# A change to a kernel

A Trainium2 kernel in raw Bass. Each change is traced through the code before it is run; then its result is given, and at the end why.

## The inputs

From the reference program:

~~~python
kernel_name = 'mk_adj_preln_d4_adj_r2_c3cbf2'
~~~

The reference program's inputs, by name, type and shape:

~~~text
x: float32 [64, 128, 256]
adj: float32 [128, 128]
L0_gnn_Wq: float32 [256, 256]
L0_gnn_Wk: float32 [256, 256]
L0_gnn_Wv: float32 [256, 256]
L1_gnn_W: float32 [256, 256]
L1_gnn_a: float32 [512, 1]
L1_gnn_beta: float32 [1]
L2_gnn_weight: float32 [256, 256]
L2_gnn_bias: float32 [256]
L3_gnn_Wq: float32 [256, 256]
L3_gnn_bq: float32 [256]
L3_gnn_Wk: float32 [256, 256]
L3_gnn_bk: float32 [256]
L3_gnn_Wv: float32 [256, 256]
L3_gnn_bv: float32 [256]
L3_gnn_Wo: float32 [256, 256]
L3_gnn_bo: float32 [256]
~~~

## The kernel

This version passes the check below. Parts that the changes do not touch are left out, as marked.

~~~python
from contextlib import ExitStack
import numpy as np
import concourse.bass as bass
from concourse import mybir
F32 = mybir.dt.float32
F32R = mybir.dt.float32r
ALU = mybir.AluOpType
ACT = mybir.ActivationFunctionType
AX_X = mybir.AxisListType.X
def gnn_stack_kernel(nc, x, adj, w):
    GRAPHS, N, D = x.shape
    PAIRS = GRAPHS // 2
    C = D // 128
# ... lines 14 to 21 left out
    with ExitStack() as ctx:
        def sb(name, shape, dt=F32):
            return ctx.enter_context(nc.sbuf_tensor(name, shape, dt))
        def sem(name):
            return ctx.enter_context(nc.semaphore(name))
        banks = ctx.enter_context(nc.psum_tensor("bank", [128, 8, 512], F32))
        bank = [banks[:, i, :] for i in range(8)]
# ... lines 29 to 31 left out
        m_qk = [sb(f"m_qk{k}", [128, C, D], F32R) for k in range(2)]
        wv0T = [sb(f"wv0T{k}", [128, C, D], F32R) for k in range(2)]
        w1 = sb("w1", [128, C, D + 2])
# ... lines 35 to 78 left out
        valb = [sb(f"val{b}", [128, 2, D + 2]) for b in range(4)]
        val = valb[0]
# ... lines 81 to 109 left out
        def since(n):
            return max(n, 0) if isinstance(n, int) else n
# ... lines 112 to 137 left out
        def transposes(pe_ps, src=xn):
            for c in range(C):
                for g in range(2):
                    ins = nc.tensor.transpose(pe_ps[:, c * 2 * N + g * N:c * 2 * N + (g + 1) * N],
                                              src[:, g, c * 128:(c + 1) * 128], ident[:, :])
            return ins
        hT_high = hTs[0][:, :, :, :].rearrange("p c g n -> p (c g n)")
        hT_low = hTs[1][:, :, :, :].rearrange("p c g n -> p (c g n)")
        hT_flat = hT[:, :, :, :].rearrange("p c g n -> p (c g n)")
        hTs_of = [hTs, yTs[0]]
        hT_of = [hT, hT2]
        def flat(tile):
            return tile[:, :, :, :].rearrange("p c g n -> p (c g n)")
        x_first, x_second, x_third, x_loaded = sem("l0_x_first"), sem("l0_x_second"), sem("l0_x_third"), sem("l0_x_loaded")
        xn_ready, tr_done, hT_ready = sem("l0_xn_ready"), sem("l0_tr_done"), sem("l0_hT_ready")
        t_done, tT_ready, v_done, v_ready = sem("l0_t_done"), sem("l0_tT_ready"), sem("l0_v_done"), sem("l0_v_ready")
        rel_done, relm_ready, rt_done = sem("l0_rel_done"), sem("l0_relm_ready"), sem("l0_rt_done")
        n2_ready, rn_ready = sem("l0_norm2_ready"), sem("l0_rnorm_ready")
        high_ready, low_ready = sem("l0_high_ready"), sem("l0_low_ready")
        stats_ready, rstd_ready = sem("l0_stats_ready"), sem("l0_rstd_ready")
        out_done, x_done, dstep = sem("l0_out_done"), sem("l0_x_done"), sem("l0_dve_step")
        l0_x_done, l0_xn_ready = x_done, xn_ready
        w_high, v_high, relm_high, relm_low = sem("l0_w_high"), sem("l0_v_high"), sem("l0_relm_high"), sem("l0_relm_low")
# ... lines 161 to 167 stand in the diff
        c_high, wv_low, consts_ready, nadjT_ready = sem("c_high"), sem("c_wv_low"), sem("c_consts_ready"), sem("c_nadjT_ready")
        w1T_ready, deg_step, deg_root, adjn_ready = sem("c_w1T_ready"), sem("c_deg_step"), sem("c_deg_root"), sem("c_adjn_ready")
        FIRST = 4
        MM, WV = bank[7], bank[6]
        W1, WA, AT = MM, MM, WV
        raw = [sb(f"raw{k}", [128, C, D]) for k in range(5)]
        wq0, wk0, wv0, w1T = (sb(name, [128, C, D]) for name in ("wq0", "wk0", "wv0", "w1T"))
        a12 = sb("a12", [128, 2, C])
        deg = sb("deg", [128, 6])
        adjn = sb("adjn", [128, N])
        def chunks(weight):
            return weight.rearrange("(c p) n -> p c n", p=128)
        def as_chunks(ps):
            return ps[:, :].rearrange("p (c n) -> p c n", c=C)
        l1_stats_ready, l1_rstd_ready, l1_shift_ready = sem("l1_stats_ready"), sem("l1_rstd_ready"), sem("l1_shift_ready")
        l1_xn_ready, l1_tr_done, l1_hT_ready, l1_step = sem("l1_xn_ready"), sem("l1_tr_done"), sem("l1_hT_ready"), sem("l1_dve_step")
        l1_even_step, l1_even_stats, l1_even_root = sem("l1_even_step"), sem("l1_even_stats"), sem("l1_even_root")
# ... lines 185 to 193 left out
        def relu_norm(act, p, b, dst, shift_ready, done=0):
            act.wait_ge(shift_ready, p + 1 - done)
            for g in range(2):
                ins = nc.scalar.activation(dst[:, g, :], x_of(p, g), ACT.Relu, bias=shift[:, b, g:g + 1],
# ... lines 198 to 231 left out
        def normalise_early(act, q):
            act.wait_ge(l2_two_shift, q // 4 + 1)
            if q < 2:
                act.wait_ge(l1_tr_done, PAIRS - 1 + q)
            else:
                act.wait_ge(l2_yt_done, q - 1)
            for g in range(2):
                ins = nc.scalar.activation(xnb[q % 2][:, g, :], x_of(q, g), ACT.Relu, bias=shift_two[:, 2 * q + g:2 * q + g + 1],
                                           scale=rstd_two[:, 2 * q + g:2 * q + g + 1])
            ins.then_inc(l2_xn_ready, 1)
        def gathered_high(act, p, b):
            act.wait_ge(l2_yt_done, p + 1)
            act.wait_ge(l2_out_done, since(p - 1))
            nc.scalar.copy(yT_high[b], bank[b][:, :]).then_inc(l2_high_ready, 1)
        def gathered_low(dve, p, b):
            dve.wait_ge(l2_high_ready, p + 1)
            nc.vector.tensor_tensor(yT_low[b], bank[b][:, :], yT_high[b].bitcast(F32), ALU.subtract).then_inc(l2_yt_ready, 1)
        def update_two(dve, p, b):
            dve.wait_ge(l2_out_done, p + 1)
            dve.wait_ge(l2_bias_done, p + 1)
            nc.vector.tensor_tensor(x_pair(p), bank[2 + b][:, :].rearrange("p (g d) -> p g d", g=2), x_pair(p),
# ... lines 253 to 261 left out
        def sums_odd(act, i):
            act.wait_ge(l0_x_done, 2 * i + 2)
            act.wait_ge(l1_odd_squares, since(i))
            for g in range(2):
                ins = nc.scalar.activation(odd_terms[:, g, :], x_of(2 * i + 1, g), ACT.Identity, scale=-1.0 / (16 * D),
                                           accum_out=mean_odd[:, bass.ds(2 * i + g, 1)])
            ins.then_inc(l1_odd_sums, 1)
# ... lines 269 to 281 left out
        def centre_first(pool, p, turned, freed):
# ... lines 283 to 291 left out
            ins.then_inc(l1_xn_ready, 1)
# ... lines 293 to 316 left out
            return ins
        def node_product(ps_g, weight, g):
            for c in range(C):
                ins = nc.tensor.matmul(ps_g, hT[:, c, g, :], weight[:, c, :], start=(c == 0), stop=(c == C - 1))
            return ins
        PARTS = ((0, 0), (0, 1), (1, 0))
        def split_product(ps, lhsT, rhs):
            terms = [(a, b, c) for c in range(C) for a, b in PARTS]
            for n, (a, b, c) in enumerate(terms):
                ins = nc.tensor.matmul(ps, lhsT(a, c), rhs(b, c), start=(n == 0), stop=(n == len(terms) - 1))
            return ins
        def node_split_product(ps_g, weight, g, parts=hTs):
            return split_product(ps_g, lambda k, c: parts[k][:, c, g, :], lambda k, c: weight[k][:, c, :])
        def feature_product(ps, weight, parts=hTs):
            for m in range(C):
                ins = split_product(ps[:, m * 2 * N:(m + 1) * 2 * N],
                                    lambda k, c: weight[k][:, c, m * 128:(m + 1) * 128],
                                    lambda k, c: parts[k][:, c, :, :].rearrange("p g n -> p (g n)"))
            return ins
        HT, TT, VV, RR, RT, OO = bank[0:6]
        AP = OO
        plain = wide[:, 0, 0:3, :].rearrange("p i n -> p (i n)")
        l0_v_ready, l0_relm_low, l0_out_done = v_ready, relm_low, out_done
        def relation_outputs(p):
            nc.tensor.wait_ge(l0_x_done, since(p))
            nc.tensor.wait_ge(l0_v_ready, p + 1)
            nc.tensor.wait_ge(l0_relm_low, p + 1)
            for g in range(2):
                for n, (a, b) in enumerate(PARTS):
                    ins = nc.tensor.matmul(bank[5][:, g * D:(g + 1) * D], rels[a][:, g, :], vals[b][:, g, :],
                                           start=(n == 0), stop=(n == len(PARTS) - 1))
            ins.then_inc(l0_out_done, 1)
        with nc.Block() as block:
            @block.sync
            def _(sp):
                sp.dma_start(wq0[:, :, :], chunks(w["L0_gnn_Wq"])).then_inc(qk_loaded, 16)
                sp.dma_start(xs[:, 2:4, :], x[2:4, :, :].rearrange("g n d -> n g d")).then_inc(x_second, 16)
                sp.dma_start(wv0[:, :, :], chunks(w["L0_gnn_Wv"])).then_inc(wv_loaded, 16)
                sp.dma_start(adj_sb[:, :], adj).then_inc(adj_loaded, 16)
                sp.dma_start(w1[:, :, 0:D], chunks(w["L1_gnn_W"])).then_inc(w1_loaded, 16)
                with nc.allow_non_contiguous_dma("columns of small vectors"):
                    sp.dma_start(a12[:, :, :].rearrange("p k c -> p (k c)"),
# ... lines 359 to 367 left out
            def _(pe):
                def turn(p, b):
                    pe.wait_ge(xn_ready, p + 1)
                    pe.wait_ge(hT_ready, since(p))
                    transposes(HT, xnb[b]).then_inc(tr_done, 1)
# ... lines 373 to 378 left out
                def t_product(p, b):
                    pe.wait_ge(low_ready, p + 1)
                    feature_product(TT, m_qk, hTs_of[b]).then_inc(t_done, 1)
# ... lines 382 to 386 left out
                def relation(p, b):
                    pe.wait_ge(tT_ready, p + 1)
                    pe.wait_ge(hT_ready, p + 1)
                    pe.wait_ge(relm_ready, since(p))
                    for g in range(2):
                        for c in range(C):
                            ins = nc.tensor.matmul(RR[:, g * N:(g + 1) * N], tT[:, c, g, :], hT_of[b][:, c, g, :],
                                                   start=(c == 0), stop=(c == C - 1))
                    ins.then_inc(rel_done, 1)
                def turn_weight(ps, src):
                    for c in range(C):
                        for e in range(C):
                            ins = nc.tensor.transpose(ps[:, c * D + e * 128:c * D + (e + 1) * 128],
                                                      src[:, e, c * 128:(c + 1) * 128], ident[:, :])
                    ins.then_inc(turned, 1)
                def project_a():
                    pe.wait_ge(w1T_ready, 1)
                    for c in range(C):
                        for f in range(C):
                            ins = nc.tensor.matmul(WA[:, 2 * c:2 * c + 2], w1T[:, f, c * 128:(c + 1) * 128],
                                                   a12[:, :, f], start=(f == 0), stop=(f == C - 1))
                    ins.then_inc(wa_done, 1)
                pe.wait_ge(c_plain, 1)
# ... lines 410 to 425 stand in the diff
                nc.tensor.transpose(AP[:, 0:N], adj_sb[:, :], ident[:, :]).then_inc(plain_adjT_done, 1)
                pe.wait_ge(wv_low, 1)
                values(0, 0)
                relation(0, 0)
                pe.wait_ge(w1_loaded, 32)
                turn_weight(W1, w1)
                def step(p, b):
                    t_product(p, b)
                    turn(p + 1, 1 - b)
                    turn_relation(p - 1, 1 - b)
                    values(p, b)
                    relation(p, b)
                    relation_outputs(p - 1)
                step(1, 1)
                pe.wait_ge(adjn_ready, 1)
                nc.tensor.transpose(AT[:, 0:N], adjn[:, :], ident[:, :]).then_inc(adjT_done, 1)
                step(2, 0)
                project_a()
                for p in range(3, 7):
                    step(p, p % 2)
                with pe.Fori(3, PAIRS // 2 - 1) as j:
                    step(2 * j + 1, 1)
                    step(2 * j + 2, 0)
# ... lines 449 to 459 stand in the diff
                    act.wait_ge(tr_done, p + 1)
                    act.wait_ge(v_done, since(p - 1))
                    nc.scalar.activation(flat(hTs_of[b][0]), HT[:, :], ACT.Relu).then_inc(high_ready, 1)
                def relu_T(p, b):
                    act.wait_ge(low_ready, p + 1)
                    act.wait_ge(rel_done, since(p - 1))
                    nc.scalar.activation(flat(hT_of[b]), HT[:, :], ACT.Relu).then_inc(hT_ready, 1)
                def copy_t(p):
                    act.wait_ge(t_done, p + 1)
                    nc.scalar.copy(tT[:, :, :, :].rearrange("p c g n -> p (c g n)"), TT[:, :]).then_inc(tT_ready, 1)
                def copy_v(p):
                    act.wait_ge(v_done, p + 1)
                    act.wait_ge(out_done, since(p))
                    nc.scalar.copy(vals[0][:, :, :], VV[:, :].rearrange("p (g n) -> p g n", g=2)).then_inc(v_high, 1)
                def relation_high(p):
                    act.wait_ge(rt_done, p + 1)
                    act.wait_ge(out_done, since(p))
                    nc.scalar.copy(rels[0][:, :, :], RT[:, 0:2 * N].rearrange("p (g n) -> p g n", g=2)).then_inc(relm_high, 1)
                def squares(p, b):
                    act.wait_ge(relm_ready, p + 1)
                    act.wait_ge(rn_ready, since(p))
                    for g in range(2):
                        ins = nc.scalar.activation(relsq[:, g, :], relm[b][:, g, :], ACT.Square, accum_out=norm2[:, g:g + 1])
                    ins.then_inc(n2_ready, 1)
                def weight_high(k):
                    act.wait_ge(raw_loaded[k], 16)
                    nc.scalar.copy((w2, wq3, wk3, wv3, wo3)[k][0][:, :, :], raw[k][:, :, :]).then_inc(w_high, 1)
                act.dma_start(xs[:, 0:2, :], x[0:2, :, :].rearrange("g n d -> n g d")).then_inc(x_first, 16)
                act.dma_start(wk0[:, :, :], chunks(w["L0_gnn_Wk"])).then_inc(qk_loaded, 16)
                act.dma_start(xs[:, 4:2 * FIRST, :], x[4:2 * FIRST, :, :].rearrange("g n d -> n g d")).then_inc(x_third, 16)
                for k, name in enumerate(("L2_gnn_bias", "L3_gnn_bv", "L3_gnn_bo")):
                    act.dma_start(rows[:, k, :], w[name].rearrange("(o n) -> o n", o=1).to_broadcast([128, D])).then_inc(rows_loaded, 16)
                act.dma_start(beta[:, :], w["L1_gnn_beta"].rearrange("(o n) -> o n", o=1).to_broadcast([128, 1])).then_inc(rows_loaded, 16)
# ... lines 493 to 502 stand in the diff
                nc.scalar.activation(hT_flat, HT[:, :], ACT.Relu).then_inc(hT_ready, 1)
                copy_t(0)
                relu_high(1, 1)
                relu_T(1, 1)
                copy_v(0)
                def step(p, b, i=None):
                    copy_t(p)
                    relu_high(p + 1, 1 - b)
                    relation_high(p - 1)
                    squares(p - 1, 1 - b)
                    if i is not None and b:
                        sums_odd(act, i)
                    relu_T(p + 1, 1 - b)
                    if i is not None and not b:
                        squares_odd(act, i)
                    copy_v(p)
                for p in range(1, 7):
                    step(p, p % 2, (p - 3) // 2 if p > 2 else None)
                    if p < 6:
                        weight_high(p - 1)
                with act.Fori(3, PAIRS // 2 - 1) as j:
                    step(2 * j + 1, 1, j - 1)
                    step(2 * j + 2, 0, j - 1)
# ... lines 526 to 539 stand in the diff
                    pool.wait_ge(n2_ready, p + 1)
                    pool.wait_ge(x_done, since(p))
                    nc.gpsimd.tensor_tensor(rnorm[:, :], norm2[:, :], mhalf[:, 0:2], ALU.pow).then_inc(rn_ready, 1)
                nc.gpsimd.memset(mhalf[:, :], -0.5).then_inc(c_mhalf, 1)
                nc.gpsimd.memset(ident[:, :], 0.0).then_inc(c_zeros, 1)
                pool.wait_ge(c_zeros, 1)
                nc.gpsimd.affine_select(out=ident[:, :], in_=ident[:, :], compare_op=ALU.not_equal, fill=1.0,
                                        base=0, pattern=[[-1, 128]], channel_multiplier=1).then_inc(c_ident, 1)
                pool.wait_ge(c_mhalf, 1)
                inverse_root(pool, 0, stats_ready, rstd_ready, 0)
                inverse_root(pool, 1, stats_ready, rstd_ready, 1)
                pool.wait_ge(deg_step, 2)
                nc.gpsimd.tensor_tensor(deg[:, 4:5], deg[:, 2:3], mhalf[:, 0:1], ALU.pow).then_inc(deg_root, 1)
                inverse_root(pool, 2, stats_ready, rstd_ready, 0)
                pool.wait_ge(tr_done, 1)
                centre(pool, 2, 0, rstd_ready, xn_ready)
                def step(p, b):
                    inverse_root(pool, p + 2, stats_ready, rstd_ready, b)
# ... lines 558 to 571 left out
            def _(dve):
# ... lines 573 to 580 left out
                def normalise(p):
                    dve.wait_ge(rstd_ready, p + 1)
                    for g in range(2):
                        ins = nc.vector.tensor_scalar(xnb[p][:, g, :], x_of(p, g), mv[:, p, g, 0:1], rstd[:, p, g:g + 1],
                                                      ALU.subtract, ALU.mult)
# ... lines 586 to 599 left out
                def copy_w1T():
                    dve.wait_ge(turned, 2)
                    nc.vector.tensor_copy(w1T[:, :, :], as_chunks(W1)).then_inc(w1T_ready, 1)
# ... lines 603 to 605 left out
                def constants():
# ... lines 607 to 609 left out
                    nc.vector.tensor_copy(w1[:, :, D:D + 2], WA[:, 0:2 * C].rearrange("p (c k) -> p c k", k=2))
# ... lines 611 to 613 left out
                def weight_low(k):
                    dve.wait_ge(w_high, k + 1)
                    high, low = (w2, wq3, wk3, wv3, wo3)[k]
                    nc.vector.tensor_tensor(low[:, :, :], raw[k][:, :, :], high[:, :, :].bitcast(F32), ALU.subtract)
                def low_part(p, b):
                    dve.wait_ge(high_ready, p + 1)
                    nc.vector.scalar_tensor_tensor(flat(hTs_of[b][1]), HT[:, :], 0.0, flat(hTs_of[b][0]).bitcast(F32), ALU.max,
                                                   ALU.subtract).then_inc(low_ready, 1)
                def mask(p, b):
                    dve.wait_ge(rel_done, p + 1)
                    dve.wait_ge(rt_done, since(p - 1))
                    dve.wait_ge(n2_ready, since(p - 1))
                    nc.vector.tensor_tensor(relm[b][:, :, :], RR[:, 0:2 * N].rearrange("p (g n) -> p g n", g=2),
                                            adjT_pair, ALU.mult).then_inc(relm_ready, 1)
                def relation_low(p):
                    dve.wait_ge(relm_high, p + 1)
                    nc.vector.tensor_tensor(rels[1][:, :, :], RT[:, 0:2 * N].rearrange("p (g n) -> p g n", g=2),
                                            rels[0][:, :, :].bitcast(F32), ALU.subtract).then_inc(relm_low, 1)
                def low_v(p):
                    dve.wait_ge(v_high, p + 1)
                    nc.vector.tensor_tensor(vals[1][:, :, :], VV[:, :].rearrange("p (g n) -> p g n", g=2),
                                            vals[0][:, :, :].bitcast(F32), ALU.subtract).then_inc(v_ready, 1)
                def update(p):
                    dve.wait_ge(rn_ready, p + 1)
                    dve.wait_ge(out_done, p + 1)
                    for g in range(2):
                        ins = nc.vector.scalar_tensor_tensor(x_of(p, g), OO[:, g * D:(g + 1) * D], rnorm[:, g:g + 1],
                                                             x_of(p, g), ALU.mult, ALU.add)
                    ins.then_inc(x_done, 1)
                nc.vector.memset(plain, 0.0).then_inc(c_plain, 1)
                dve.wait_ge(x_first, 16)
# ... lines 645 to 656 stand in the diff
                low_part(1, 1)
                dve.wait_ge(plain_adjT_done, 1)
                nc.vector.tensor_copy(adjT[:, :], AP[:, 0:N])
                statistics(3, 1)
                mask(0, 0)
                low_v(0)
                def step(p, b):
                    low_part(p + 1, 1 - b)
                    relation_low(p - 1)
                    dve.wait_ge(xn_ready, p + 2)
                    statistics(p + 3, 1 - b)
                    mask(p, b)
                    update(p - 1)
                    low_v(p)
                normal_adjacency()
                copy_w1T()
                for p in range(1, 7):
# ... lines 674 to 686 left out
                for n, p in enumerate(range(PAIRS - 3, PAIRS)):
                    if p + 1 < PAIRS:
                        low_part(p + 1, (p + 1) % 2)
                    relation_low(p - 1)
                    mask(p, p % 2)
                    update(p - 1)
                    low_v(p)
                    if n == 0:
                        moments_even(dve, p // 2)
                relation_low(PAIRS - 1)
                update(PAIRS - 1)
            xn_ready, tr_done, hT_ready, dstep = l1_xn_ready, l1_tr_done, l1_hT_ready, l1_step
            h_done, val_ready, e_done = sem("l1_h_done"), sem("l1_val_ready"), sem("l1_e_done")
            e_ready, leaky_ready, nmax_ready = sem("l1_e_ready"), sem("l1_leaky_ready"), sem("l1_nmax_ready")
            exp_ready, rinv_ready, prob_ready = sem("l1_exp_ready"), sem("l1_rinv_ready"), sem("l1_prob_ready")
            pt_done, pt_ready, att_done = sem("l1_pt_done"), sem("l1_pt_ready"), sem("l1_att_done")
            neg_ready, eu_ready, added, x_done = sem("l1_neg_ready"), sem("l1_eu_ready"), sem("l1_added"), sem("l1_x_done")
# ... lines 704 to 710 stand in the diff
                nc.tensor.wait_ge(l1_x_done, since(p - 2))
                if p == 0:
                    nc.tensor.wait_ge(l0_x_done, PAIRS)
                for g in range(2):
                    ins = nc.tensor.matmul(UU[p % 3][:, g * D:(g + 1) * D], attT[:, g, :], valb[p % 4][:, g, 0:D], start=True, stop=True)
                ins.then_inc(l1_att_done, 1)
            def turned_bank(p):
                return bank[4] if p >= PAIRS - 2 else bank[3]
            def turn_prob(p):
                nc.tensor.wait_ge(l1_prob_ready, p + 1)
                nc.tensor.wait_ge(l1_pt_ready, since(p))
                if p >= PAIRS - 2:
                    nc.tensor.wait_ge(l1_e_ready, PAIRS)
                for g in range(2):
                    ins = nc.tensor.transpose(turned_bank(p)[:, g * N:(g + 1) * N], att_b[p % 2][:, g, :], ident[:, :])
                ins.then_inc(l1_pt_done, 1)
            def elu(p):
                nc.vector.wait_ge(l1_added, p + 1)
                nc.vector.scalar_tensor_tensor(x_pair(p), bank[5 + p % 3][:, :].rearrange("p (g d) -> p g d", g=2), 0.0, x_pair(p),
                                               ALU.max, ALU.add).then_inc(l1_x_done, 1)
            @block.tensor
# ... lines 732 to 740 stand in the diff
                    transposes(HT, xnb[p % 2]).then_inc(tr_done, 1)
                def spread(p):
                    pe.wait_ge(val_ready, p + 1)
                    pe.wait_ge(e_ready, since(p))
                    for g in range(2):
                        ins = nc.tensor.transpose(EE[:, g * N:(g + 1) * N],
                                                  valb[p % 4][:, g, D + 1:D + 2].to_broadcast([128, N]), ident[:, :])
                    ins.then_inc(e_done, 1)
                def step(p):
                    product(p)
                    if p + 1 < PAIRS:
                        turn(p + 1)
                    else:
                        gather_nodes(pe, HT, 0, xn, l2_xn_ready).then_inc(l2_yt_done, 1)
                    if p >= 3:
                        attend(p - 3)
                    spread(p)
                    if p >= 2:
                        turn_prob(p - 2)
                pe.wait_ge(consts_ready, 1)
                pe.wait_ge(nadjT_ready, 1)
                pe.wait_ge(l0_v_ready, PAIRS)
                product(0)
# ... lines 764 to 770 stand in the diff
            @block.scalar
            def _(act):
# ... lines 773 to 779 stand in the diff
                    nc.scalar.copy(attT[:, :, :], turned_bank(p)[:, 0:2 * N].rearrange("p (g n) -> p g n", g=2)).then_inc(pt_ready, 1)
                def copy_hT(p):
                    act.wait_ge(tr_done, p + 1)
                    nc.scalar.activation(hT_flat, HT[:, :], ACT.Relu).then_inc(hT_ready, 1)
                def softmax_exp(p):
                    act.wait_ge(nmax_ready, p + 1)
                    act.wait_ge(prob_ready, since(p - 1))
                    for g in range(2):
                        ins = nc.scalar.activation(exp_b[p % 2][:, g, :], leaky_b[p % 2][:, g, :], ACT.Exp,
                                                   bias=nmax_b[p % 2][:, g:g + 1], accum_out=rsum_b[p % 2][:, g:g + 1])
                    ins.then_inc(exp_ready, 1)
                def elu_negative(p):
                    act.wait_ge(att_done, p + 1)
                    act.wait_ge(eu_ready, since(p))
                    nc.scalar.activation(neg_u[:, :, :].rearrange("p g d -> p (g d)"), UU[p % 3][:, :], ACT.Relu,
                                         scale=-1.0).then_inc(neg_ready, 1)
                def elu_exp(p):
                    act.wait_ge(neg_ready, p + 1)
                    act.wait_ge(added, since(p - 1))
                    nc.scalar.activation(exp_u[p % 2][:, :, :], neg_u[:, :, :], ACT.Exp, scale=-1.0).then_inc(eu_ready, 1)
                def elu_parts(p):
                    elu_negative(p)
                    elu_exp(p)
                def step(p):
                    if p >= 3:
                        copy_pT(p - 3)
                    copy_h(p)
                    if p + 1 < PAIRS:
                        copy_hT(p + 1)
                    if p >= 1:
                        softmax_exp(p - 1)
                    if p >= 3:
# ... lines 812 to 819 stand in the diff
                copy_pT(PAIRS - 4)
                copy_h(PAIRS - 1)
                normalise_early(act, 1)
                gathered_high(act, 0, 0)
                softmax_exp(PAIRS - 2)
                copy_pT(PAIRS - 3)
                gathered_high(act, 1, 1)
                normalise_early(act, 2)
                softmax_exp(PAIRS - 1)
                copy_pT(PAIRS - 2)
                normalise_early(act, 3)
                gathered_high(act, 2, 0)
                elu_parts(PAIRS - 4)
                copy_pT(PAIRS - 1)
                normalise_early(act, 4)
                gathered_high(act, 3, 1)
                elu_parts(PAIRS - 3)
                normalise_early(act, 5)
                gathered_high(act, 4, 0)
                elu_parts(PAIRS - 2)
                normalise_early(act, 6)
                gathered_high(act, 5, 1)
                elu_parts(PAIRS - 1)
                normalise_early(act, 7)
            @block.gpsimd
            def _(pool):
                def add(p):
                    pool.wait_ge(eu_ready, p + 1)
                    nc.gpsimd.tensor_tensor(x_pair(p), x_pair(p), exp_u[p % 2][:, :, :], ALU.add).then_inc(added, 1)
                for p in range(PAIRS):
                    if p in (22, 28):
# ... lines 851 to 857 stand in the diff
                    if p >= 4:
                        add(p - 4)
                    if p + 2 < PAIRS:
                        centre_first(pool, p + 2, tr_done, p + 1)
                for p in range(4):
                    add_bias_two(pool, p)
                add(PAIRS - 4)
                add_bias_two(pool, 4)
                add(PAIRS - 3)
                add_bias_two(pool, 5)
                add(PAIRS - 2)
                add(PAIRS - 1)
            @block.vector
            def _(dve):
                def masked(p):
                    dve.wait_ge(e_done, p + 1)
                    dve.wait_ge(val_ready, p + 1)
                    for g in range(2):
                        ins = nc.vector.scalar_tensor_tensor(masked_e[:, g, :], EE[:, g * N:(g + 1) * N], valb[p % 4][:, g, D:D + 1],
# ... lines 877 to 941 left out
            YT, OO, TQ, TQ1 = bank[0:2], bank[2:4], bank[7], bank[6]
            @block.tensor
            def _(pe):
# ... lines 945 to 955 left out
                attend(PAIRS - 3)
                turn_prob(PAIRS - 2)
# ... lines 958 to 960 left out
                attend(PAIRS - 2)
                turn_prob(PAIRS - 1)
# ... lines 963 to 965 left out
                attend(PAIRS - 1)
# ... lines 967 to 977 left out
            def _(act):
# ... lines 979 to 989 left out
                nc.scalar.copy(hT_high, TQ[:, :]).then_inc(l3_high_ready, 1)
# ... lines 991 to 1001 left out
            def _(dve):
# ... lines 1003 to 1013 left out
                dve.wait_ge(l1_xn_ready, PAIRS)
# ... lines 1015 to 1028 left out
                nc.vector.tensor_tensor(hT_low, TQ[:, :], hT_high.bitcast(F32), ALU.subtract).then_inc(l3_low_ready, 1)
# ... lines 1030 to 1042 left out
            SS, PT, OT, TQ = bank[0:4], bank[4:6], bank[6], bank[7]
# ... lines 1044 to 1059 left out
            def _(pe):
                def turn(p, b):
                    pe.wait_ge(xn_ready, p - 1)
                    pe.wait_ge(q_ready, since(p))
                    transposes(TQ, xnb[b]).then_inc(tr_done, 1)
# ... lines 1065 to 1087 left out
                def turn_prob(p, r):
                    last = isinstance(p, int) and p == LAST
                    if last and r == 3:
                        pe.wait_ge(last_prob_ready, 1)
                        pe.wait_ge(pt_ready, R * LAST + 1)
                    else:
                        pe.wait_ge(prob_ready, R * p + r + 1)
                        if not last or r < 2:
                            pe.wait_ge(pt_ready, since(R * p + r - 1))
                    for i in range(QUAD):
                        ins = nc.tensor.transpose(PT[r % 2][:, i * N:(i + 1) * N], prob[:, r, i, :], ident[:, :])
                    ins.then_inc(pt_done, 1)
                def attend(p, v):
                    pe.wait_ge(pt_ready, R * p + R)
                    pe.wait_ge(x_done, p - 1 if isinstance(p, int) and p == LAST - 1 else since(p))
                    for g in range(2):
                        for c in range(C):
                            for r in range(R):
                                h = c * R + r
                                ins = nc.tensor.matmul(OT[HD * r:HD * (r + 1), (g * C + c) * N:(g * C + c + 1) * N],
                                                       valb[v][:, g, HD * h:HD * (h + 1)], prob_turned[v % 2][r][:, g * C + c, :],
                                                       start=True, stop=True)
                    ins.then_inc(o_done, 1)
                def attend_last():
                    pe.wait_ge(pt_ready, R * LAST + 3)
                    for g in range(2):
                        for c in range(C):
                            for r in range(R):
                                h = c * R + r
                                ins = nc.tensor.matmul(last_o[g][HD * r:HD * (r + 1), c * N:(c + 1) * N],
                                                       valb[LAST % 4][:, g, HD * h:HD * (h + 1)],
# ... lines 1119 to 1132 left out
                def period(p, v):
                    if has(p, 2):
                        attend(p - 2, (v + 2) % 4)
# ... lines 1136 to 1140 left out
                    if has(p, 1):
                        turn_prob(p - 1, 2)
                        turn_prob(p - 1, 3)
                    if isinstance(p, int) and p == LAST:
                        project_o(LAST - 2, TQ)
                        attend(LAST - 1, (LAST - 1) % 4)
                    if has(p, 0, LAST):
                        project_k(p + 1)
                    turn_prob(p, 0)
                    if has(p, 0, LAST):
                        project_v(p + 1)
                    if has(p, 0, LAST - 1):
                        turn(p + 2, v % 2)
                    turn_prob(p, 1)
# ... lines 1155 to 1171 left out
                turn_prob(LAST, 2)
                turn_prob(LAST, 3)
# ... lines 1174 to 1176 left out
            def _(act):
                def relu_high(p, ps=TQ):
                    act.wait_ge(tr_done, p + 1)
                    act.wait_ge(v_done, since(p))
                    nc.scalar.activation(hT_high, ps[:, :], ACT.Relu).then_inc(high_ready, 1)
# ... lines 1182 to 1195 left out
                def copy_o_last(g):
                    act.wait_ge(half_done, g + 1)
                    act.wait_ge(y_done, LAST)
                    nc.scalar.copy(oTs[0][:, g, :, :].rearrange("p c n -> p (c n)"), last_o[g][:, 0:D]).then_inc(half_high, 1)
                def copy_pT(p, r, b):
                    act.wait_ge(pt_done, R * p + r + 1)
                    act.wait_ge(o_done, since(p - 1 if r < 2 else p))
                    nc.scalar.copy(prob_turned[b][r], PT[r % 2][:, :].rearrange("p (i n) -> p i n", n=N)).then_inc(pt_ready, 1)
                def copy_o(p):
                    act.wait_ge(o_done, p + 1)
                    act.wait_ge(y_done, since(p))
                    nc.scalar.copy(oTs[0][:, :, :, :].rearrange("p g c n -> p (g c n)"), OT[:, :]).then_inc(o_high_ready, 1)
# ... lines 1208 to 1269 left out
            def _(dve):
# ... lines 1271 to 1276 left out
                def copy_v(p):
                    dve.wait_ge(v_done, p + 1)
                    dve.wait_ge(o_done, since(p - 3))
                    nc.vector.tensor_tensor(valb[p % 4][:, :, 0:D], VV[:, :].rearrange("p (g d) -> p g d", g=2),
                                            rows[:, 1:2, :].to_broadcast([128, 2, D]), ALU.add).then_inc(v_ready, 1)
# ... lines 1282 to 1298 left out
                def low_h(p, ps=TQ):
                    dve.wait_ge(high_ready, p + 1)
                    nc.vector.scalar_tensor_tensor(hT_low, ps[:, :], 0.0, hT_high.bitcast(F32), ALU.max,
                                                   ALU.subtract).then_inc(low_ready, 1)
                def low_o(p):
                    dve.wait_ge(o_high_ready, p + 1)
                    nc.vector.tensor_tensor(oTs[1][:, :, :, :].rearrange("p g c n -> p (g c n)"), OT[:, :],
                                            oTs[0][:, :, :, :].rearrange("p g c n -> p (g c n)").bitcast(F32),
                                            ALU.subtract).then_inc(o_ready, 1)
# ... lines 1308 to 1322 left out
                def copy_pT_last(r):
                    dve.wait_ge(pt_done, R * LAST + r + 1)
                    dve.wait_ge(o_done, LAST - 1)
                    nc.vector.tensor_copy(prob_turned[LAST % 2][r], PT[r % 2][:, :].rearrange("p (i n) -> p i n", n=N)).then_inc(last_pt_ready, 1)
                def low_o_half(g):
                    dve.wait_ge(half_high, g + 1)
                    nc.vector.tensor_tensor(oTs[1][:, g, :, :].rearrange("p c n -> p (c n)"), last_o[g][:, 0:D],
                                            oTs[0][:, g, :, :].rearrange("p c n -> p (c n)").bitcast(F32),
                                            ALU.subtract).then_inc(half_low, 1)
# ... lines 1332 to 1353 left out
                def period(p):
# ... lines 1355 to 1379 left out
                    copy_v(p + 1)
                copy_q(0)
                copy_k(0)
                copy_v(0)
# ... lines 1384 to 1415 left out
~~~

## The check

Each version is built for the chip and then run in the instruction-level simulator with its race detector on. The run must end, and the outputs must be finite and agree with the reference within bounds. A version can fail by a data race, a semaphore race, a deadlock, NaN or inf, wrong values, a read of memory that it has not written, or a refusal by the build. The simulator fills memory that was never written with NaN and refuses most reads of bytes that still belong to an earlier tile.

## Change 1, to the kernel above

~~~diff
--- before.py
+++ after.py
@@ -161,7 +161,7 @@
         qk_loaded, wv_loaded, w1_loaded, adj_loaded = sem("c_qk_loaded"), sem("c_wv_loaded"), sem("c_w1_loaded"), sem("c_adj_loaded")
         rows_loaded = sem("c_rows_loaded")
         raw_loaded = [sem(f"c_raw_loaded{k}") for k in range(5)]
-        c_plain = sem("c_plain")
+        c_plain, m_low = sem("c_plain"), sem("c_m_low")
         c_zeros, c_ident, c_mhalf = sem("c_zeros"), sem("c_ident"), sem("c_mhalf")
         m_done, turned, wa_done, adjT_done = sem("c_m_done"), sem("c_turned"), sem("c_wa_done"), sem("c_adjT_done")
         plain_adjT_done = sem("c_plain_adjT_done")
@@ -410,16 +410,19 @@
                 for _ in range(6):
                     nc.tensor.matmul(OO[:, 0:D], plain[:, 0:128], plain[:, 128:128 + D], start=True, stop=True)
                 pe.wait_ge(qk_loaded, 32)
-                for d in range(C):
+                def query_key(d):
                     for e in range(C):
                         ins = nc.tensor.matmul(MM[:, d * D:(d + 1) * D], wq0[:, e, d * 128:(d + 1) * 128],
                                                wk0[:, e, :], start=(e == 0), stop=(e == C - 1))
-                ins.then_inc(m_done, 1)
+                    ins.then_inc(m_done, 1)
+                query_key(0)
                 pe.wait_ge(c_ident, 1)
                 pe.wait_ge(xn_ready, 1)
                 transposes(HT).then_inc(tr_done, 1)
+                query_key(1)
                 pe.wait_ge(wv_loaded, 16)
                 turn_weight(WV, wv0)
+                pe.wait_ge(m_low, 1)
                 t_product(0, 0)
                 turn(1, 1)
                 pe.wait_ge(adj_loaded, 16)
@@ -449,11 +452,12 @@
                 t_product(PAIRS - 1, 1)
                 turn_relation(PAIRS - 2, 0)
                 values(PAIRS - 1, 1)
+                pe.wait_ge(l1_xn_ready, 1)
+                pe.wait_ge(hT_ready, PAIRS)
+                transposes(HT).then_inc(l1_tr_done, 1)
                 relation(PAIRS - 1, 1)
                 relation_outputs(PAIRS - 2)
                 turn_relation(PAIRS - 1, 1)
-                pe.wait_ge(l1_xn_ready, 1)
-                transposes(HT).then_inc(l1_tr_done, 1)
             @block.scalar
             def _(act):
                 def relu_high(p, b):
@@ -493,10 +497,13 @@
                 with nc.allow_non_contiguous_dma("columns of small vectors"):
                     act.dma_start(bq[:, :], w["L3_gnn_bq"].rearrange("(c p) -> p c", p=128)).then_inc(rows_loaded, 16)
                     act.dma_start(bk[:, :], w["L3_gnn_bk"].rearrange("(c p) -> p c", p=128)).then_inc(rows_loaded, 16)
-                act.wait_ge(m_done, 1)
-                nc.scalar.copy(m_qk[0][:, :, :], as_chunks(MM)).then_inc(c_high, 1)
+                def query_key_high(d):
+                    act.wait_ge(m_done, d + 1)
+                    nc.scalar.copy(m_qk[0][:, d, :], MM[:, d * D:(d + 1) * D]).then_inc(c_high, 1)
+                query_key_high(0)
                 act.wait_ge(tr_done, 1)
                 nc.scalar.activation(hT_high, HT[:, :], ACT.Relu).then_inc(high_ready, 1)
+                query_key_high(1)
                 act.wait_ge(turned, 1)
                 nc.scalar.copy(wv0T[0][:, :, :], as_chunks(WV)).then_inc(c_high, 1)
                 act.wait_ge(low_ready, 1)
@@ -526,14 +533,14 @@
                 copy_t(PAIRS - 1)
                 relation_high(PAIRS - 2)
                 squares(PAIRS - 2, 0)
+                copy_v(PAIRS - 1)
+                act.wait_ge(l1_tr_done, 1)
+                act.wait_ge(rel_done, PAIRS - 1)
+                nc.scalar.activation(hT_flat, HT[:, :], ACT.Relu).then_inc(l1_hT_ready, 1)
+                relation_high(PAIRS - 1)
+                squares(PAIRS - 1, 1)
                 sums_odd(act, PAIRS // 2 - 2)
                 squares_odd(act, PAIRS // 2 - 2)
-                copy_v(PAIRS - 1)
-                relation_high(PAIRS - 1)
-                act.wait_ge(l1_tr_done, 1)
-                act.wait_ge(rel_done, PAIRS)
-                nc.scalar.activation(hT_flat, HT[:, :], ACT.Relu).then_inc(l1_hT_ready, 1)
-                squares(PAIRS - 1, 1)
             @block.gpsimd
             def _(pool):
                 def inverse_norm(p):
@@ -645,12 +652,16 @@
                 statistics(0, 0)
                 normalise(0)
                 statistics(1, 1)
-                dve.wait_ge(c_high, 1)
-                nc.vector.tensor_tensor(m_qk[1][:, :, :], as_chunks(MM), m_qk[0][:, :, :].bitcast(F32), ALU.subtract)
+                def query_key_low(d):
+                    dve.wait_ge(c_high, d + 1)
+                    return nc.vector.tensor_tensor(m_qk[1][:, d, :], MM[:, d * D:(d + 1) * D], m_qk[0][:, d, :].bitcast(F32),
+                                                   ALU.subtract)
+                query_key_low(0)
                 low_part(0, 0)
+                query_key_low(1).then_inc(m_low, 1)
                 normalise(1)
                 degrees()
-                dve.wait_ge(c_high, 2)
+                dve.wait_ge(c_high, 3)
                 nc.vector.tensor_tensor(wv0T[1][:, :, :], as_chunks(WV), wv0T[0][:, :, :].bitcast(F32),
                                         ALU.subtract).then_inc(wv_low, 1)
                 statistics(2, 0)
@@ -704,7 +715,9 @@
             l1_pt_ready, l1_x_done, l1_att_done = pt_ready, x_done, att_done
             l1_prob_ready, l1_pt_done, l1_e_ready, l1_added = prob_ready, pt_done, e_ready, added
             stats_ready, rstd_ready = l1_stats_ready, l1_rstd_ready
-            HT, HG, PT, EE, UU = bank[0], banks[:, 1:3, :], bank[3], bank[4], bank[5:8]
+            HT, PT, EE, UU = bank[0], bank[3], bank[4], bank[5:8]
+            def product_banks(p):
+                return banks[:, 6:8, :] if p in (1, 3) else banks[:, 1:3, :]
             nmax_b, rsum_b, rinv = [small[:, 0:2], small[:, 8:10]], [small[:, 2:4], small[:, 6:8]], small[:, 4:6]
             def attend(p):
                 nc.tensor.wait_ge(l1_pt_ready, p + 1)
@@ -732,9 +745,9 @@
             def _(pe):
                 def product(p):
                     pe.wait_ge(hT_ready, p + 1)
-                    pe.wait_ge(val_ready, since(p))
-                    for g in range(2):
-                        ins = node_product(HG[:, g, 0:D + 2], w1, g)
+                    pe.wait_ge(val_ready, since(p - 1 if p < 4 else p))
+                    for g in range(2):
+                        ins = node_product(product_banks(p)[:, g, 0:D + 2], w1, g)
                     ins.then_inc(h_done, 1)
                 def turn(p):
                     pe.wait_ge(xn_ready, p + 1)
@@ -764,7 +777,19 @@
                 turn(1)
                 relation_outputs(PAIRS - 1)
                 spread(0)
-                for p in range(1, PAIRS):
+                product(1)
+                turn(2)
+                product(2)
+                spread(1)
+                turn(3)
+                product(3)
+                spread(2)
+                turn_prob(0)
+                turn(4)
+                attend(0)
+                spread(3)
+                turn_prob(1)
+                for p in range(4, PAIRS):
                     step(p)
                 pe.wait_ge(val_ready, PAIRS)
                 gather_nodes(pe, bank[1], 1, xn2, l2_xn_ready).then_inc(l2_yt_done, 1)
@@ -773,7 +798,7 @@
                 def copy_h(p):
                     act.wait_ge(h_done, p + 1)
                     act.wait_ge(att_done, since(p - 3))
-                    nc.scalar.copy(valb[p % 4][:, :, :], HG[:, :, 0:D + 2]).then_inc(val_ready, 1)
+                    nc.scalar.copy(valb[p % 4][:, :, :], product_banks(p)[:, :, 0:D + 2]).then_inc(val_ready, 1)
                 def copy_pT(p):
                     act.wait_ge(pt_done, p + 1)
                     act.wait_ge(att_done, since(p))
@@ -812,8 +837,9 @@
                         elu_parts(p - 3)
                 for p in range(PAIRS - 1):
                     step(p)
+                    if p == 1:
+                        sums_odd(act, PAIRS // 2 - 1)
                     if p == 2:
-                        sums_odd(act, PAIRS // 2 - 1)
                         squares_odd(act, PAIRS // 2 - 1)
                     if p == PAIRS - 3:
                         normalise_early(act, 0)
@@ -851,7 +877,7 @@
                         root_two(pool, (p - 22) // 6)
                     if p == 8:
                         root_even(pool, PAIRS // 8 - 1)
-                    if p == 11:
+                    if p == 3:
                         root_odd(pool, PAIRS // 8 - 1)
                     if p >= 2:
                         pool.wait_ge(prob_ready, p - 1)
~~~

### Trace

1. The hunks in order:
   - Adds semaphore `m_low`.
   - PE, first block: `query_key(d)` writes half d of `MM` (bank 7) and adds 1 to `m_done` per half. `query_key(1)` moves behind `transposes(HT)`, and `m_low` is awaited before `t_product(0, 0)`.
   - PE, first layer's tail: the `transposes(HT)` of the next layer moves before `relation(PAIRS - 1, 1)` and gains a wait on `hT_ready`.
   - ACT head: `query_key_high(0)` and `(1)` split the copy out of `MM`, so `c_high` now reaches 3.
   - ACT tail: reordered, and `rel_done` is awaited to PAIRS - 1.
   - DVE: `query_key_low(0)` and `(1)`. The `wv0T` wait becomes `c_high` 3.
   - Second layer: `HG` is replaced by `product_banks(p)`, which is banks 6 and 7 for p of 1 and 3, else banks 1 and 2.
   - `product` has a looser `val_ready` wait, and the PE start is unrolled for p of 1 to 3.
   - `copy_h` reads the new banks.
   - `sums_odd` moves to p == 1, and `root_odd` to p == 3.

2. Shapes. `flat(...)` is read from `HT[:, :]`, which is 512 wide, as C * 2 * N with N = 128. So C = 2 and D = 256. `MM[:, 0:256]` and `MM[:, 256:512]` are both inside bank 7, which is 512 fp32 columns. Both halves lie in the same four quadrants.

3. Do the start flags of half 1 spoil half 0? `start=(e == 0)` in `query_key(1)` clears has_written bits over the bank, but no data. Half 0 had `stop` at e = 1 and nothing adds to it later, so the values stand.

4. Is bank 7 kept apart between engines?
   - PE runs `query_key(0)` (m_done = 1), then `pe.wait_ge(c_ident, 1)`, `pe.wait_ge(xn_ready, 1)`, `transposes(HT)`, then `query_key(1)`.
   - ACT runs `act.wait_ge(m_done, d + 1)` with d = 0, then `nc.scalar.copy(m_qk[0][:, 0, :], MM[:, 0:256])`.
   - From m_done = 1 ACT may read bank 7. PE needs only `c_ident` (Pool) and `xn_ready` 1 before it writes bank 7 again.
   - `xn_ready` 1 comes from DVE's `normalise(0)`. It waits on `rstd_ready` 1, from Pool's `inverse_root`, behind DVE's statistics. DVE's first wait on `c_high` is printed after `normalise(0)`. Nothing printed on that path waits for ACT's copy.
   - So the ACT read of columns 0 to 255 and the PE write of columns 256 to 511 have no edge between them, in one bank and the same quadrants.

5. Does having disjoint columns save it? The Trainium skill's PSUM page says the collision goes by bank and quadrant, not by address, with TensorE-write against a ScalarE or VectorE read among the cases measured. The hardware does not arbitrate. The columns do not help.

6. The second reader of half 0. DVE runs `dve.wait_ge(c_high, 1)` and reads `MM[:, 0:256]` in `query_key_low(0)`. This comes after `normalise(0)` and `statistics(1, 1)`, while `normalise(0)` is what releases PE's transposes and then `query_key(1)`. PE waits for nothing after `query_key_low(0)`: the new `m_low` wait comes only at `t_product(0, 0)`. So the DVE read and the PE write are unordered too, and by program flow they fall close together.

7. ACT against DVE on bank 7.
   - `query_key_high(1)` waits for `m_done` 2 only. `query_key_low(0)` may still be reading the bank, since ACT does not wait for `low_ready` until later.
   - In the other direction `query_key_low(1)` waits `c_high` 2, which closes it against `query_key_high(1)`.
   - The surrounding code does guard such read pairs. `relu_T` has `act.wait_ge(low_ready, p + 1)` before reading `HT`, although both are reads. Before the change, the single `m_done` gave PE, then ACT, then DVE in a chain on bank 7, with no later PE write until after `wv_low`.

8. Count of `c_high`. Increments are high(0), high(1) and the wv0T copy, all on ACT's FIFO queue. Waits for 1, 2 and 3 match. `wv_low` follows both lows, so the later `turn_weight(W1, w1)` into bank 7 stays guarded.

9. First layer's tail. HT's last reader is `relu_T(15)`, and `pe.wait_ge(hT_ready, PAIRS)` covers it, with low_part before it through `low_ready`. `hT_flat` is overwritten after `rel_done` PAIRS - 1: pair 14 used `hT`, while pair 15 uses `hT2` (b = 1), so `relation(15)` does not read it. This closes. `relation_high(15)` waits `rt_done` 16, from `turn_relation(15)`, which depends on no later ACT work that is printed.

10. Second layer, `product_banks`.
   - product(1) writes banks 6 and 7. Their earlier users (`AT`, `WA`) are behind `consts_ready` and `nadjT_ready`.
   - product(2) writes banks 1 and 2 after `val_ready` 1, so copy_h(0) has read them.
   - product(3) waits `val_ready` 2, so copy_h(1) is done.
   - product(4) waits `val_ready` 4, so copy_h(3) has left banks 6 and 7 before attend(1) in step(4) writes bank 6.
   - attend(0) writes bank 5, behind `l0_x_done` PAIRS.

11. Can the unrolled start stall? PE's turn_prob(0) needs `prob_ready` 1, from spread(0). ACT's step(3) begins with copy_pT(0), which needs turn_prob(0). PE reaches that after product(3), whose `hT_ready` 4 comes from ACT's step(2). spread(2) needs `val_ready` 3, also step(2). attend(0) needs copy_pT(0), and spread(3) needs copy_h(3). No cycle appears.

12. The odd statistics. `sums_odd` in ACT's step(1) waits `l0_x_done` 16, which needs `relation_outputs(PAIRS - 1)`. PE issues that after turn(1), before product(1), so ACT's work through step(0) suffices. `squares_odd` in step(2) precedes Pool's p == 3 need without waiting on it. The bodies of `root_odd` and the readers of its result are left out.

13. Weighing. The second-layer and tail rearrangements close on their waits. Bank 7 at the start does not: `query_key(1)` on PE writes it with no order against ACT's `query_key_high(0)` or DVE's `query_key_low(0)`, and ACT's `query_key_high(1)` is unordered with DVE's `query_key_low(0)`. The missing edges hold on every schedule and come at the very beginning of the run. The forecast is that the race detector reports a PSUM bank conflict on bank 7. What doubt remains is whether the detector looks at banks or only at bytes, since the columns are disjoint.

Verdict before the run: it fails with a data race (chance of passing: 14 in 100).

### Result

The version failed with a data race.

~~~text
PsumBankConflict: PSUM bank conflict (core 0): Activation READ(bank) and the earlier PE WRITE(bank) both use PSUM bank 7, partitions 0-31, and nothing orders them: the earlier instruction is PE instruction #14 and engine Activation is only synchronized with PE instructions through #8.
Prior Instruction I-108 :  PE Matmult out=[dt.float32@bank_set+3840:[[4096, 128], [1, 256]]] in=[dt.float32@wk0_set+256:[[512, 128], [1, 256]], dt.float32@wq0_set+384:[[512, 128], [1, 128]]] start_tensor_calc=False stop_tensor_calc=True tile_size=(128, 128) tile_position=(0, 0)  update:S[c_m_done]++1
Current Instruction I-670 : ACT TensorCopy wait:S[c_m_done]>=1 out=[dt.float32r@m_qk0_set:[[512, 128], [1, 256]]] in=[dt.float32@bank_set+3584:[[4096, 128], [1, 256]]]  update:S[c_high]++1
~~~

## Trying a fix

Step 4 found this: PE instruction I-108 at bank offset 3840 (7 * 512 + 256) is `query_key(1)`, and ACT's I-670 at 3584 is `query_key_high(0)`. Giving half 1 the idle `TT` also cures steps 6 and 7 while keeping the overlap.

~~~diff
--- before.py
+++ after.py
@@ -336,4 +336,5 @@
         HT, TT, VV, RR, RT, OO = bank[0:6]
         AP = OO
+        m_banks = (MM, TT)
         plain = wide[:, 0, 0:3, :].rearrange("p i n -> p (i n)")
         l0_v_ready, l0_relm_low, l0_out_done = v_ready, relm_low, out_done
@@ -413,5 +414,5 @@
                 def query_key(d):
                     for e in range(C):
-                        ins = nc.tensor.matmul(MM[:, d * D:(d + 1) * D], wq0[:, e, d * 128:(d + 1) * 128],
+                        ins = nc.tensor.matmul(m_banks[d][:, 0:D], wq0[:, e, d * 128:(d + 1) * 128],
                                                wk0[:, e, :], start=(e == 0), stop=(e == C - 1))
                     ins.then_inc(m_done, 1)
@@ -500,5 +501,5 @@
                 def query_key_high(d):
                     act.wait_ge(m_done, d + 1)
-                    nc.scalar.copy(m_qk[0][:, d, :], MM[:, d * D:(d + 1) * D]).then_inc(c_high, 1)
+                    nc.scalar.copy(m_qk[0][:, d, :], m_banks[d][:, 0:D]).then_inc(c_high, 1)
                 query_key_high(0)
                 act.wait_ge(tr_done, 1)
@@ -655,5 +656,5 @@
                 def query_key_low(d):
                     dve.wait_ge(c_high, d + 1)
-                    return nc.vector.tensor_tensor(m_qk[1][:, d, :], MM[:, d * D:(d + 1) * D], m_qk[0][:, d, :].bitcast(F32),
+                    return nc.vector.tensor_tensor(m_qk[1][:, d, :], m_banks[d][:, 0:D], m_qk[0][:, d, :].bitcast(F32),
                                                    ALU.subtract)
                 query_key_low(0)
~~~

Each half now passes from PE to ACT to DVE in its own bank, by `m_done` and `c_high`. `t_product(0, 0)` overwrites `TT` only after `m_low`, which follows both reads of half 1. No wait or count changes, so no new cycle arises. The remaining risk is a fault hidden behind this early stop, in the rearranged tail or the second layer, where the left-out `centre` and `root_odd` bodies matter. Chance of passing: 80 in 100.

The patched version passed the check.

The run confirms the cause: with half 1 in `TT` the conflict is gone, though the patched version was not run on a chip. The patch cures the fault. It adds no wait and keeps the split; it only ties up bank 1 until `m_low`. That `TT` is "idle" before rests partly on left-out lines. The DVE pairs and the later hunks passed together with it; none was tested alone.

## Why change 1 failed

By the Trainium skill's PSUM page, a TensorE write against a ScalarE read of one bank and quadrant collides even at disjoint columns. If they overlap in time, a chip raises the error and the reader mostly gets wrong data, so the result on a chip could be wrong. Before the change, one `m_done` after both halves kept ACT and DVE from reading while PE still wrote.

The trace in hindsight. The forecast was right. Steps 4 and 5 decided it and hold: the missing edge, and the bank rule. The result settles step 13's doubt whether the detector looks at banks or bytes: it reports disjoint columns.



Steps 9 and 12 count with PAIRS = 16, which no printed line gives. The Pool loop `for p in range(PAIRS)` calls `root_two` at `if p in (22, 28)`, which 16 pairs would never reach, so 15, 16 and pair 14 there should read PAIRS - 1, PAIRS and pair PAIRS - 2. The waits are written in PAIRS and the buffer arguments are printed, so the conclusions stand.

Steps 4, 9, 10, 11 and 12 lean partly on left-out lines: `inverse_root`, the statistics, `turn_relation`, the value products and the masks. The second fault of steps 6 and 7, DVE's `query_key_low(0)` against `query_key(1)` and `query_key_high(1)`, was not run to a message; the patched version's separate banks remove it.

To carry over. When one PSUM product is split into parts that are signalled separately, check that each later part's matmul, and any reader on another engine, is ordered against the readers of the earlier part, or uses another bank or other quadrants; disjoint columns of one bank and quadrant do not protect it.
